# A change to a kernel

A Trainium2 kernel in raw Bass. Each change is traced through the code before it is run; then its result is given, and at the end why.

## The inputs

From the reference program:

~~~python
kernel_name = 'mk_xattn_ffn_d2_seqx_r8_3b5448'
~~~

The reference program's inputs, by name, type and shape:

~~~text
x: float32 [4, 256, 512]
ctx_4096: float32 [4, 1601, 512]
L0_xattn_Wq_d: float32 [512, 64]
L0_xattn_W_qk: float32 [64, 512]
L0_xattn_Wkv_d: float32 [512, 32]
L0_xattn_Wv_u: float32 [32, 512]
L0_ffn_weight_q: int32 [512, 512]
L0_ffn_scale: float32 [512, 4]
L0_ffn_zero_point: float32 [512, 4]
L0_ffn_bias: float32 [512]
L1_xattn_Wq: float32 [1536, 512]
L1_xattn_Wk: float32 [384, 512]
L1_xattn_Wv: float32 [384, 512]
L1_xattn_Wo: float32 [512, 1536]
L1_ffn_W: float32 [512, 512]
L1_ffn_b: float32 [512]
L1_ffn_A: float32 [512, 32]
L1_ffn_Bmat: float32 [32, 512]
L1_ffn_LiMEs: float32 [8, 32]
~~~

## The kernel

This version passes the check below. Parts that the changes do not touch are left out, as marked.

~~~python
from contextlib import ExitStack
import concourse.bass as bass
from concourse import mybir
F32 = mybir.dt.float32
F32R = mybir.dt.float32r
I32 = mybir.dt.int32
ALU = mybir.AluOpType
ACT = mybir.ActivationFunctionType
AX = mybir.AxisListType.X
ds = bass.ds
P = 128
BANK = 512
B, T, D = 4, 256, 512
NC = 1601
DC = D // P
TT = T // P
EPS = 1e-5
H0, HD0, LQ = 16, 32, 64
S0 = float(HD0) ** -0.5
H1, KV1, HD1 = 16, 4, 96
S1 = float(HD1) ** -0.5
G = 4
NG = H0 // G
GC = G * T
QT = GC // P
R, NE = 32, 8
ONE = 1
# ... lines 28 to 33 left out
    def __init__(self, engine, sem, per, b=0):
        self.engine, self.sem, self.n = engine, sem, 0
# ... lines 36 to 39 left out
    def link(self, ins):
        self.mark(ins)
        self.engine.wait_ge(self.sem, self.base + self.n)
def layernorm(dve, chain, out, x, st, mv, v, t, u, y, pause=lambda: None):
# ... lines 44 to 51 left out
    for _ in range(3):
# ... lines 53 to 63 left out
def build(nc, A, out):
    q_scr = nc.dram_tensor("q_scr", (B, NG, 2, HD1, GC), F32, kind="Internal").ap()
    x_scr = nc.dram_tensor("x_scr", (B, P, TT * D), F32, kind="Internal").ap()
    lt_scr = nc.dram_tensor("lt_scr", (B, P, DC * T), F32, kind="Internal").ap()
    y_scr = nc.dram_tensor("y_scr", (B, P, TT * D), F32, kind="Internal").ap()
    z_scr = nc.dram_tensor("z_scr", (B, R, T), F32, kind="Internal").ap()
    with ExitStack() as ctx:
        ident = ctx.enter_context(nc.sbuf_tensor("ident", [P, P], F32))
        ps = ctx.enter_context(nc.psum_tensor("ps", [P, 8 * BANK], F32))
# ... lines 73 to 84 left out
def latent_attention_and_ffn(nc, A, ident, ps, ln, q_scr, x_scr, lt_scr, wkvh, wkvl, wo_scr, w1_scr):
    NP = 4
    rows = [BANK, BANK, BANK, NC - 3 * BANK]
    KT = -(-NC // P)
    last_rows = NC - (KT - 1) * P
    keys = [P] * (KT - 1) + [last_rows]
    cuts = widths(NC, 4)
    NI = QT * len(cuts)
    HW = HD0 + 1
    STEPS_F = 2 * LN_STEPS + NG * (1 + TT * 2 - 1) + 2
    with ExitStack() as ctx:
        def sb(name, shape, dt=F32):
            return ctx.enter_context(nc.sbuf_tensor(name, shape, dt))
# ... lines 98 to 100 left out
        def counted(name):
            in_loop.append(sem(name))
            return in_loop[-1]
# ... lines 104 to 110 left out
        wqk = sb("wqk", [LQ, H0, 3 * HD0])
        wkv = sb("wkv", [P, DC, 3 * HD0])
        wvu = sb("wvu", [P, NG * 2, 2, HW])
        w0T = sb("w0T", [P, DC, D])
# ... lines 115 to 127 stand in the diff
        ast = sb("ast", [HD1 + 1, H0 * T], F32R)
        pr = sb("pr", [P, 2, GC])
        osb = sb("osb", [P, BANK])
# ... lines 131 to 133 left out
        tmp = sb("tmp", [P, TT, G * HD0])
        qst = sb("qst", [HD1, 2, 2, BANK], F32R)
        const = sem("const")
# ... lines 137 to 140 left out
        w1_st, wo_st = sem("w_1_stored"), [sem("w_o_stored0"), sem("w_o_stored1")]
        xa_in, x_in = counted("xa_in"), counted("x_in")
        ctx_in = [counted("ctx_in0"), counted("ctx_in1")]
# ... lines 144 to 149 stand in the diff
        ahi, alo = counted("a_hi"), counted("a_lo")
        mx_mm, mx_done, mxr_done = counted("max_scores"), counted("max_part"), counted("max_ready")
        row_mm, row_done = counted("max_turned"), counted("max_row")
        s_mm, exp_done, av_mm, o_done = counted("scores"), counted("probs"), counted("values"), counted("o_copied")
        bd_mm, post_done = counted("o_turned"), counted("x_attended")
        ffn_mm, ffn_done = counted("ffn_product"), counted("ffn_added")
        q_mm, qhi, qlo = counted("q_product"), counted("q_hi"), counted("q_lo")
        q_st = [counted("q_stored0"), counted("q_stored1")]
        x1_st = counted("x1_stored")
        step_a, step_f = counted("dve_step_a"), counted("dve_step_f")
# ... lines 160 to 163 left out
        T_O = T_1 + DC
# ... lines 165 to 167 left out
        wo_rows = wqn[:, :, :].rearrange("p a n -> p (a n)").rearrange("p (a n) -> p a n", n=H1 * HD1)
        wo_out = qst[:, :, :, :].rearrange("p j a n -> p j (a n)").bitcast(F32)
        def bank(i, n=BANK):
# ... lines 171 to 177 stand in the diff
        def max_cut(g, i):
            if g == 0:
                return i % QT, i // QT, first_cuts[i // QT], i % 4
# ... lines 181 to 185 left out
        def _(sp):
            for r in range(3):
                sp.dma_start(wkv[:, :, r * HD0:(r + 1) * HD0],
                             A["L0_xattn_Wkv_d"].rearrange("(c p) n -> p c n", p=P)).then_inc(w_lat, 16)
            def load(b):
                for p in range(NP):
                    sp.wait_ge(ctx_tp, ONE + b * 16 + 4 * max(p - 1, 0))
                    r0 = p * BANK
                    if rows[p] == BANK:
                        src = A["ctx_4096"][ds(b, 1), r0:r0 + BANK, :].rearrange("o (a p) d -> p (o a) d", p=P)
                        sp.dma_start(cnat[:, p % 2, :, :], src).then_inc(ctx_in[p % 2], 16)
                    else:
                        src = A["ctx_4096"][ds(b, 1), r0:r0 + rows[p], :].rearrange("o p d -> p (o d)")
                        sp.dma_start(cnat[0:rows[p], p % 2, 0, :], src).then_inc(ctx_in[p % 2], 16)
# ... lines 200 to 204 left out
            def store_q(e):
                for hp in range(8):
                    sp.wait_ge(qhi, ONE + e * 8 + hp + 1)
                    sp.wait_ge(qlo, ONE + e * 8 + hp + 1)
                    for part in range(2):
                        dst = q_scr[ds(e, 1), hp // 2, part, :, (hp % 2) * BANK:(hp % 2 + 1) * BANK]
# ... lines 211 to 232 left out
        def _(pool):
            for s in in_loop:
                pool.sem_inc(s, ONE)
            ready = Chain(pool, const, 0)
            ready.link(pool.memset(ident[:, :], 0.0))
            ready.link(pool.affine_select(out=ident[:, :], in_=ident[:, :], compare_op=ALU.not_equal, fill=1.0,
                                          base=0, pattern=[[-1, P]], channel_multiplier=1))
            ready.link(pool.memset(wvu[:, :, :, :], 0.0))
            for h in range(2):
# ... lines 242 to 252 stand in the diff
                if n >= 2:
                    pe.wait_ge(w_ev, n - 1)
                for c in range(DC):
# ... lines 256 to 262 left out
                    elif n < T_O:
                        src = w1_rows[:, n - T_1, c * P:(c + 1) * P]
                    else:
                        src = wo_rows[:, c, (n - T_O) * HD1:(n - T_O + 1) * HD1]
                    tp = pe.transpose(bank(M0 + n % 2)[0:src.shape[1], c * P:(c + 1) * P], src, ident[:, :])
                tp.then_inc(w_tp, 1)
            def turn_ctx(e, p):
# ... lines 270 to 274 left out
                for c in range(DC):
                    for t in range(-(-rows[p] // P)):
                        m = min(P, rows[p] - t * P)
                        tp = pe.transpose(ps[:, c * BANK + t * P:c * BANK + t * P + m],
                                          cnat[0:m, p % 2, t, c * P:(c + 1) * P], ident[0:m, 0:m])
                    tp.then_inc(ctx_tp, 1)
            def c_product(e, p):
                pe.wait_ge(ctxT_a, ONE + e * 8 + 2 * p + 2)
                pe.wait_ge(ctxT_d, ONE + e * 8 + 2 * p + 2)
# ... lines 284 to 289 stand in the diff
                mm.then_inc(c_mm, 1)
            def turn_c(e, p):
                pe.wait_ge(cf_done, ONE + e * 4 + p + 1)
# ... lines 293 to 297 left out
                for t in range(-(-rows[p] // P)):
                    m = min(P, rows[p] - t * P)
                    tp = pe.matmul(bank(M2)[0:m, t * HD0:(t + 1) * HD0], cf[:, t * P:t * P + m],
                                   ident[0:HD0, 0:HD0], start=True, stop=True)
                tp.then_inc(cnat_tp, 1)
            def turn_rows(src, turned):
                for half in range(2):
                    for c in range(2):
                        for t in range(TT):
                            tp = pe.transpose(bank(M0 + half)[:, c * T + t * P:c * T + (t + 1) * P],
# ... lines 308 to 313 left out
            def turn_x(e, k, more):
                pe.wait_ge(xh_done, ONE + e * 2 + k + 1)
                if k == 0:
                    pe.wait_ge(mx_done, ONE + (e + 1) * NG * NI)
# ... lines 318 to 323 left out
            def latent_queries(e):
# ... lines 325 to 327 left out
                for c in range(DC):
                    mm = pe.matmul(bank(M2)[0:LQ, 0:T], wqd[:, c, :], xaT[:, c, :],
                                   start=(c == 0), stop=(c == DC - 1))
                mm.then_inc(cq_mm, 1)
            def queries(e, hp):
# ... lines 333 to 336 left out
                for j in range(2):
                    mm = pe.matmul(bank(M0 + hp % 2)[0:HD1, j * T:(j + 1) * T], wqk[:, 2 * hp + j, :], cq[:, :],
                                   start=True, stop=True)
                mm.then_inc(a_mm, 1)
# ... lines 341 to 353 stand in the diff
                    pe.wait_ge(*((row_done, ONE + e * 8 + 2 * g) if g > 1 else (qlo, ONE + e * 8)))
                elif i == THIRD + 2:
                    pe.wait_ge(post_done, ONE + e * NG + g - 1)
# ... lines 357 to 375 stand in the diff
                if n >= 2:
                    pe.wait_ge(exp_done, ONE + e * NG * KT + n - 1)
                else:
                    pe.wait_ge(mx_done, ONE + e * NG * NI + NI)
                for half in range(2):
# ... lines 381 to 388 stand in the diff
                if kt == 0:
                    pe.wait_ge(o_done, ONE + e * NG + g)
                pe.wait_ge(exp_done, ONE + e * NG * KT + n + 1)
                for half in range(2):
                    mm = pe.matmul(bank(OB)[64 * half:64 * half + 64, :], cv[0:keys[kt], kt, :],
                                   pr[0:keys[kt], n % 2, half * BANK:(half + 1) * BANK],
                                   start=(kt == 0), stop=(kt == KT - 1))
                mm.then_inc(av_mm, 1)
            def raise_values(e, g):
# ... lines 398 to 401 left out
                for t in range(TT):
                    for c in range(2):
                        mm = pe.matmul(bank(M2)[:, (t * 2 + c) * 2 * HW:(t * 2 + c + 1) * 2 * HW],
                                       osb[:, c * T + t * P:c * T + (t + 1) * P],
# ... lines 406 to 408 left out
            def attend(e):
                pe.wait_ge(cst_done, ONE + e * 4 + 4)
# ... lines 411 to 432 stand in the diff
                if e is not None:
                    raise_values(e, NG - 1)
# ... lines 435 to 441 left out
                if e is not None:
# ... lines 443 to 445 left out
                    for t in range(TT):
                        for c in range(DC):
                            mm = pe.matmul(bank(M0 + t), xT[:, c, t * P:(t + 1) * P], w0T[:, c, :],
                                           start=(c == 0), stop=(c == DC - 1))
                        mm.then_inc(ffn_mm, 1)
# ... lines 451 to 468 left out
                    turn_c(f, 3)
                if e is not None:
# ... lines 471 to 485 stand in the diff
                    if e is not None:
                        if hp >= 2:
                            pe.wait_ge(qlo, ONE + e * 8 + hp - 1)
                        for j in range(2):
                            h = 2 * hp + j
                            for c in range(DC):
# ... lines 492 to 499 stand in the diff
                turn_weight(n)
            pe.wait_ge(w_ev, T_O + H1)
# ... lines 502 to 507 left out
        def _(act):
            def copy_weights(first, end):
                for n in range(first, end):
                    src = bank(M0 + n % 2).rearrange("p (c m) -> p c m", c=DC)
                    if T_KV <= n < T_1:
                        act.wait_ge(w_tp, n + 1)
                        act.copy(wkvh[:, :, (n - T_KV) * P:(n - T_KV + 1) * P], src).then_inc(w_hi, 1)
                    elif n % 2 == 0:
# ... lines 516 to 518 left out
                        if n >= T_O:
                            pair = (n - T_O) // 2
                            if pair >= 2:
                                act.wait_ge(wo_st[pair % 2], 16 * (pair // 2))
                            act.copy(wo_out[:, pair % 2, 0:D], bank(M0)[0:HD1, :]).then_inc(w_ev, 1)
                            act.wait_ge(w_ev, n + 2)
                            act.dma_start(wo_scr[pair // 2, :, (pair % 2) * 2 * D:(pair % 2 + 1) * 2 * D],
                                          wo_out[:, pair % 2, :]).then_inc(wo_st[pair % 2], 16)
                        else:
                            act.copy(turned_to(n), src).then_inc(w_ev, 1)
# ... lines 529 to 533 left out
            for r in range(3):
                act.dma_start(wqk[:, :, r * HD0:(r + 1) * HD0],
                              A["L0_xattn_W_qk"].rearrange("l (h e) -> l h e", e=HD0)).then_inc(w_small, 16)
            act.wait_ge(const, 3)
            up = A["L0_xattn_Wv_u"].rearrange("l (g h c e) -> l h g c e", g=NG, h=2, c=2)
            for h in range(2):
                for c in range(2):
                    act.dma_start(wvu[64 * h:64 * h + HD0, c:2 * NG:2, h, 0:HD0], up[:, h, :, c, :])\
# ... lines 542 to 544 left out
            def turned_ctx(e, p):
                for c in (0, 2):
                    act.wait_ge(ctx_tp, ONE + e * 16 + 4 * p + c + 1)
                    act.wait_ge(c_mm, ONE + e * 4 + p)
                    act.copy(cT[:, c, 0:rows[p]], bank(c, rows[p])).then_inc(ctxT_a, 1)
            def copy_c(e, p):
                act.wait_ge(c_mm, ONE + e * 4 + p + 1)
# ... lines 552 to 567 stand in the diff
                act.copy(ast[0:HD1, hp * BANK:(hp + 1) * BANK], bank(M0 + hp % 2)[0:HD1, :]).then_inc(ahi, 1)
            def rows_of(e, g):
                for half in range(2):
                    act.wait_ge(row_mm, ONE + e * 8 + 2 * g + half + 1)
                    act.mul(ast[HD1:HD1 + 1, g * GC + half * BANK:g * GC + (half + 1) * BANK],
                            bank(row_bank(g, half))[HD1:HD1 + 1, :], -1.0).then_inc(row_done, 1)
            def attend(e):
                for g in range(NG):
                    for kt in range(KT):
# ... lines 577 to 579 left out
                        act.activation(pr[0:keys[kt], n % 2, :],
                                       ps[0:keys[kt], (n % 2) * 2 * BANK:((n % 2) * 2 + 2) * BANK],
# ... lines 582 to 586 left out
                    act.copy(osb[:, :], bank(OB)).then_inc(o_done, 1)
            def between(e, f):
# ... lines 589 to 593 left out
                    turned_ctx(f, 1)
                if e is not None:
                    turned_x(e, 0)
# ... lines 597 to 603 stand in the diff
                        copy_queries(f, hp)
                    copy_c(f, 2)
                    for hp in range(4, 8):
# ... lines 607 to 613 stand in the diff
                    act.wait_ge(xT_d, ONE + e * 2 + 2)
                    act.wait_ge(xT_a, ONE + e * 2 + 2)
                    act.wait_ge(step_f, ONE + (e + 1) * STEPS_F)
                    act.dma_start(x_scr[ds(e, 1), :, :].rearrange("o p n -> p (o n)"),
                                  x[:, :, :].rearrange("p a b -> p (a b)")).then_inc(x1_st, 16)
                    act.dma_start(lt_scr[ds(e, 1), :, :].rearrange("o p n -> p (o n)"),
                                  xT[:, :, :].rearrange("p a b -> p (a b)")).then_inc(x1_st, 16)
                if e is not None:
                    for hp in range(8):
# ... lines 623 to 626 left out
                        act.copy(qst[:, hp % 2, 0, :], bank(M0 + hp % 2)[0:HD1, :]).then_inc(qhi, 1)
                elif f is not None:
                    copy_weights(0, T_O)
                    rows_of(f, 0)
            between(None, 0)
            act.wait_ge(w_ev, T_O)
            act.dma_start(w1_scr, w1_out[:, :, :].rearrange("p a b -> p (a b)")).then_inc(w1_st, 16)
            copy_weights(T_O, T_O + H1)
# ... lines 635 to 642 left out
        def _(dve):
            def copy_weights(first, end):
                for n in range(first, end):
                    src = bank(M0 + n % 2).rearrange("p (c m) -> p c m", c=DC)
                    if T_KV <= n < T_1:
                        cols = slice((n - T_KV) * P, (n - T_KV + 1) * P)
# ... lines 649 to 651 left out
                    elif n % 2:
                        dve.wait_ge(w_tp, n + 1)
                        dve.wait_ge(w_ev, n)
                        if n >= T_O:
                            pair = (n - T_O) // 2
                            if pair >= 2:
                                dve.wait_ge(wo_st[pair % 2], 16 * (pair // 2))
# ... lines 659 to 665 stand in the diff
                for i in range(DC):
                    last = dve.tensor_scalar(w0n[:, o, i * P:(i + 1) * P], w0i[:, o, i * P:(i + 1) * P],
                                             w0z[:, o, i:i + 1], w0s[:, o, i:i + 1], ALU.subtract, ALU.mult)
                if o == DC - 1:
                    last.then_inc(w_deq, 1)
            def turned_ctx(e, p):
                for c in (1, 3):
                    dve.wait_ge(ctx_tp, ONE + e * 16 + 4 * p + c + 1)
                    dve.wait_ge(c_mm, ONE + e * 4 + p)
                    dve.tensor_copy(cT[:, c, 0:rows[p]], bank(c, rows[p])).then_inc(ctxT_d, 1)
            def split_c(e, p):
                lo = cst[HD0:2 * HD0, p * BANK:p * BANK + rows[p]]
                dve.wait_ge(cf_done, ONE + e * 4 + p + 1)
                dve.tensor_tensor(lo, bank(OB)[HD0:2 * HD0, 0:rows[p]], lo, ALU.subtract).then_inc(cst_done, 1)
            def turned_c(e, p):
                dve.wait_ge(cnat_tp, ONE + e * 4 + p + 1)
                nt, m = -(-rows[p] // P), min(P, rows[p])
                dve.tensor_copy(cv[0:m, 4 * p:4 * p + nt, 0:HD0],
                                bank(M2)[0:m, 0:nt * HD0].rearrange("p (t e) -> p t e", e=HD0)).then_inc(cv_done, 1)
# ... lines 685 to 689 left out
                    .then_inc(xah_done, 1)
            def normalise(chain, e, k, pause):
# ... lines 692 to 707 stand in the diff
                dve.wait_ge(ahi, ONE + e * 8 + hp + 1)
                dve.tensor_tensor(lo, bank(M0 + hp % 2)[2 * HD0:3 * HD0, :], lo, ALU.subtract).then_inc(alo, 1)
            def max_part(e, g, i):
                n = g * NI + i
                if i == 0:
                    dve.wait_ge(mxr_done, ONE + e * NG + g)
                dve.wait_ge(mx_mm, ONE + e * NG * NI + n + 1)
                j, ch, (_, k, _), at = max_cut(g, i)
                dve.reduce_max(pm[:, j, ch:ch + 1], bank(at)[:, 0:k], AX).then_inc(mx_done, 1)
            def max_all(e, g):
                dve.wait_ge(mx_done, ONE + e * NG * NI + (g + 1) * NI)
                dve.wait_ge(row_mm, ONE + e * 8 + 2 * g)
                dve.reduce_max(mx[:, :], pm[:, :, :], AX).then_inc(mxr_done, 1)
            def attended(chain, e, g):
# ... lines 722 to 726 left out
                chain.link(dve.reciprocal(rec[:, :], bank(M2)[:, 0:TT * G * HW]
                                          .rearrange("p (n e) -> p n e", e=HW)[:, :, HD0]))
                for t in range(TT):
                    xs = x[:, t, g * P:(g + 1) * P].rearrange("p (h c e) -> p c h e", h=2, c=2)
                    tm = tmp[:, t, :].rearrange("p (c h e) -> p c h e", c=2, h=2)
                    chain.link(dve.tensor_tensor(tm, o[:, t, :, :, 0:HD0],
                                                 r[:, t].broadcast_to([P, 2, 2, HD0]), ALU.mult))
# ... lines 734 to 738 left out
            def attend(chain, e):
                for g in range(NG):
                    items = iter(range(NI if g + 1 < NG else 0))
                    def fill(n):
                        for _ in range(n):
                            i = next(items, None)
                            if i is not None:
                                max_part(e, g + 1, i)
                    for kt in range(KT):
                        if kt + 1 < KT:
# ... lines 749 to 756 stand in the diff
                parts = iter(range(3))
                def latent_keys():
                    part = next(parts, None) if f is not None else None
# ... lines 760 to 770 left out
                for _ in range(3):
                    latent_keys()
                if e is not None:
                    turned_x(e, 0)
# ... lines 775 to 777 left out
                if e is not None:
                    for t in range(TT):
                        dve.wait_ge(ffn_mm, ONE + e * TT + t + 1)
# ... lines 781 to 784 left out
                def next_queries():
                    hp = next(pairs, None)
                    if hp is not None and f is not None:
                        split_queries(f, hp)
# ... lines 789 to 795 stand in the diff
                    next_queries()
                if f is not None:
                    split_c(f, 2)
                    for hp in range(4, 8):
                        split_queries(f, hp)
                if f is not None:
# ... lines 802 to 808 stand in the diff
                items = iter(range(NI if f is not None else 0))
                def fill(n):
                    for _ in range(n):
                        i = next(items, None)
                        if i is not None:
                            max_part(f, 0, i)
# ... lines 815 to 821 stand in the diff
                    fill(6)
                    if hp == 6 and f is not None:
# ... lines 824 to 832 left out
            copy_weights(T_O, T_O + H1)
# ... lines 834 to 840 left out
def grouped_attention(nc, A, ident, ps, ln, q_scr, x_scr, lt_scr, y_scr, z_scr, wkvh, wkvl, wo_scr, w1_scr, h8all,
# ... lines 842 to 845 left out
    rows = [T] * 6 + [NC - 5 * T]
    NK = T + NC
    KT = -(-NK // P)
    keys = [P] * (KT - 1) + [NK - (KT - 1) * P]
    cuts = widths(NK, 4)
    NI = QT * len(cuts)
    RING = (KV1 - 1) * NI + KV1 * (1 + TT * G)
    XW = rows[-1] + 1
    with ExitStack() as ctx:
        def sb(name, shape, dt=F32):
            return ctx.enter_context(nc.sbuf_tensor(name, shape, dt))
# ... lines 857 to 859 left out
        def counted(name):
            in_loop.append(sem(name))
            return in_loop[-1]
# ... lines 863 to 866 left out
        qh = sb("qh", [HD1 + 1, 2, GC], F32R)
        ql = sb("ql", [HD1, 2, GC], F32R)
# ... lines 869 to 871 left out
        xT = sb("xT1", [P, DC, T])
        x = sb("x1", [P, TT, D])
        o = sb("o1", [P, GC])
# ... lines 875 to 881 left out
        zb = sb("zb", [R, T])
        one = sb("one", [HD1 + 1, 2])
        w_small, const = sem("w_small1"), sem("const1")
        wo_in = counted("wo_in")
        x_in, piece_in = counted("x1_in"), [counted("piece_in0"), counted("piece_in1")]
        q_in = [counted("q_in0"), counted("q_in1")]
        tp, xh_done, xl_done = counted("piece_turned"), counted("piece_hi"), counted("piece_lo")
        k_mm, khi, klo, v_mm, vhi, v_done = counted("k_product"), counted("k_hi"), counted("k_lo"), counted("v_product"), counted("v_hi"), counted("v_lo")
        mx_mm, mx_done = counted("first_max_scores1"), counted("first_max_part1")
        ring_mm, ring_done, mxr_done = counted("ring_product"), counted("ring_read"), counted("max_ready1")
        row_mm, row_done = counted("max_turned1"), counted("max_row1")
        s_mm, phi, exp_done = counted("scores1"), counted("probs_hi"), counted("probs1")
        plo = counted("probs_lo")
        av_mm, o_done = counted("values1"), counted("o_copied1")
        n_done, xT_tp, xT_a, xT_d = counted("x_normal"), counted("x_turned1"), counted("xT1_by_act"), counted("xT1_by_dve")
        z_mm, z_done, h8_mm, h8_done = counted("z_product"), counted("z_copied"), counted("h8_product"), counted("h8_kept")
        dl_mm, dl_done, h_mm, h_done = counted("dl_product"), counted("dl_kept"), counted("h_product"), counted("h_added")
        y_st, z_st = counted("y_stored"), counted("z_stored")
        step = counted("dve_step1")
        block = ctx.enter_context(nc.Block())
        OB, M0 = 4, 6
        def bank(i, n=BANK):
            return ps[:, i * BANK:i * BANK + n]
        lt = nat[:, LAT % 2, :, :].rearrange("p a d -> p (a d)")[:, 0:DC * T].rearrange("p (c m) -> p c m", c=DC)
# ... lines 906 to 908 left out
        ph, pl = parts[:, 0, :, 0:GC], parts[:, 1, :, 0:GC]
# ... lines 910 to 929 left out
        def _(sp):
            with sp.Fori(0, B) as b:
# ... lines 932 to 939 left out
                for p in range(NP):
# ... lines 941 to 950 left out
                    else:
# ... lines 952 to 954 left out
                        if rows[p] > n2:
                            src = A["ctx_4096"][ds(b, 1), r0 + n2:r0 + rows[p], :].rearrange("o p d -> p (o d)")
                            sp.dma_start(nat[0:rows[p] - n2, p % 2, 2, :], src).then_inc(piece_in[p % 2], 16)
# ... lines 958 to 974 left out
        def _(pool):
            for s in in_loop:
                pool.sem_inc(s, ONE)
            ready = Chain(pool, const, 0)
# ... lines 979 to 992 left out
        def _(pe):
# ... lines 994 to 1027 left out
            def first_max(e, p, j):
# ... lines 1029 to 1038 left out
                pe.matmul(bank(j % 4)[:, 0:k], qh[0:HD1, 0, j * P:(j + 1) * P], kh[0:HD1, 0, p * T:p * T + k],
                          start=True, stop=True).then_inc(mx_mm, 1)
            def values_of(e, p):
                items = iter(range(QT))
                def fill():
                    j = next(items, None)
                    if j is not None:
                        first_max(e, p, j)
                for t in range(-(-rows[p] // P)):
# ... lines 1048 to 1061 left out
                    three(bank(M0 + i % 2)[0:m, 0:W],
                          lambda l, c: (xh, xl)[l][:, p % 2, c, t * P:t * P + m],
                          lambda r, c: (wkvh, wkvl)[r][:, c, W:2 * W], fill).then_inc(v_mm, 1)
                for _ in range(QT):
                    fill()
            def ring_item(e, kind, kv, i):
                n = ring[kind, kv, i]
                at = bank(M0 + n % 2)
# ... lines 1070 to 1101 left out
            def scores(e, kv, kt, fill):
                n = kv * KT + kt
                if kt == 0:
                    pe.wait_ge(row_done, ONE + e * 2 * KV1 + 2 * kv + 2)
                if n >= 2:
                    pe.wait_ge(exp_done, ONE + e * KV1 * KT * 2 + 2 * (n - 1))
                k0, m = kt * P, keys[kt]
                for half in range(2):
                    out = bank((n % 2) * 2 + half)[0:m, :]
                    cols = slice(half * BANK, (half + 1) * BANK)
                    pe.matmul(out, kh[:, kv, k0:k0 + m], qh[:, kv % 2, cols], start=True, stop=False)
                    pe.matmul(out, kl[:, kv, k0:k0 + m], qh[0:HD1, kv % 2, cols], start=False, stop=False)
                    mm = pe.matmul(out, kh[0:HD1, kv, k0:k0 + m], ql[:, kv % 2, cols], start=False, stop=True)
                    mm.then_inc(s_mm, 1)
                    if half == 0:
                        fill()
# ... lines 1118 to 1132 left out
            def attend(e):
                pe.wait_ge(klo, ONE + (e + 1) * NP * KV1)
                pe.wait_ge(mx_done, ONE + (e + 1) * NP * QT)
                for kv in range(KV1):
                    items = iter(beside(kv))
                    def fill():
                        item = next(items, None)
                        if item:
                            ring_item(e, *item)
# ... lines 1142 to 1162 left out
            def forward(e, f, step):
# ... lines 1164 to 1183 left out
                if step == 2:
                    pe.wait_ge(z_done, ONE + e + 1)
                    pe.matmul(bank(M0)[:, 0:NE], zb[:, 1:T:2], liT[:, :], start=True, stop=True).then_inc(dl_mm, 1)
            def between(e, f):
# ... lines 1188 to 1193 left out
                for p in range(NP):
                    if p == NP - 1 and e is None:
                        pe.wait_ge(const, 2)
# ... lines 1197 to 1215 left out
            pe.wait_ge(const, 5)
# ... lines 1217 to 1224 left out
        def _(act):
            def piece_hi(e, p):
# ... lines 1227 to 1231 left out
                act.copy(xh[:, p % 2, :, 0:rows[p]], lt if p == LAT else turned(rows[p])).then_inc(xh_done, 1)
            def keys_hi(e, p, kv):
                i, n, c0 = p * KV1 + kv, rows[p] + rows[p] % 2, p * T
                act.wait_ge(k_mm, ONE + e * NP * KV1 + i + 1)
                act.copy(kh[0:HD1, kv, c0:c0 + n], bank(OB + i % 2)[0:HD1, 0:n]).then_inc(khi, 1)
# ... lines 1237 to 1274 left out
            def forward(e, step):
                if step == 1:
                    act.wait_ge(z_mm, ONE + e + 1)
                    act.wait_ge(z_st, ONE + e * 16)
                    act.copy(zb[:, :], bank(M0)[0:R, 0:T]).then_inc(z_done, 1)
# ... lines 1280 to 1284 left out
            def between(e, f):
                if f is not None:
                    piece_hi(f, 0)
                for p in range(NP):
# ... lines 1289 to 1297 left out
                    if p == 1 and e is not None:
                        act.wait_ge(xT_tp, ONE + e * 2 + 1)
                        act.copy(xT[:, 0:2, :], bank(M0).rearrange("p (c m) -> p c m", c=2)).then_inc(xT_a, 1)
# ... lines 1301 to 1313 left out
        def _(dve):
# ... lines 1315 to 1330 left out
            def first_max(e, p):
                for j in range(QT):
# ... lines 1333 to 1336 left out
                    dve.wait_ge(mx_mm, ONE + e * NP * QT + p * QT + j + 1)
                    dve.reduce_max(pm[:, j, p:p + 1], bank(j % 4)[:, 0:rows[p]], AX).then_inc(mx_done, 1)
# ... lines 1339 to 1342 left out
            def max_all(e, kv):
                if kv == 0:
                    dve.wait_ge(mx_done, ONE + (e + 1) * NP * QT)
                else:
                    dve.wait_ge(ring_done, ONE + e * RING + ring["max", kv, NI - 1] + 1)
                dve.wait_ge(row_mm, ONE + e * 2 * KV1 + 2 * kv)
                dve.reduce_max(mx[:, :], pm[:, :, 0:(NP if kv == 0 else len(cuts))], AX).then_inc(mxr_done, 1)
            def ring_item(e, kind, kv, i):
                n = ring[kind, kv, i]
                at = bank(M0 + n % 2)
# ... lines 1353 to 1358 left out
                if kind == "out":
                    before = ring["out", kv, i - TT] if i >= TT else ring["sum", kv, 0]
                    dve.wait_ge(ring_done, ONE + e * RING + before + 1)
# ... lines 1362 to 1364 left out
                if kind == "max":
                    j, ch = i // len(cuts), i % len(cuts)
# ... lines 1367 to 1373 left out
            def attend(e):
                for kv in range(KV1):
                    items = iter(beside(kv))
                    def fill(n):
                        for _ in range(n):
                            item = next(items, None)
                            if item:
                                ring_item(e, *item)
# ... lines 1382 to 1408 left out
            def between(chain, e, f):
# ... lines 1410 to 1418 left out
                for p in range(NP):
# ... lines 1420 to 1438 left out
                    if p == 1 and e is not None:
                        dve.wait_ge(xT_tp, ONE + e * 2 + 2)
                        dve.tensor_copy(xT[:, 2:4, :], bank(M0 + 1).rearrange("p (c m) -> p c m", c=2)).then_inc(xT_d, 1)
# ... lines 1442 to 1447 left out
def mixture(nc, A, ident, ps, y_scr, z_scr, h8all, dlall, out):
    NA = B * NE
    with ExitStack() as ctx:
        def sb(name, shape, dt=F32):
            return ctx.enter_context(nc.sbuf_tensor(name, shape, dt))
# ... lines 1453 to 1472 left out
        y_in, z_in, w_in, const = sem("y_in"), sem("z_in"), sem("w_in"), sem("const2")
# ... lines 1474 to 1477 left out
        def bank(i, n=BANK):
            return ps[:, i * BANK:i * BANK + n]
        @block.sync
        def _(sp):
# ... lines 1482 to 1492 left out
        def _(pool):
            pool.memset(ones[:, :], 1.0).then_inc(const, 1)
            pool.memset(zp[R:R + 1, :, :], 1.0).then_inc(const, 1)
        @block.tensor
        def _(pe):
            pe.wait_ge(const, 2)
# ... lines 1499 to 1517 left out
        def _(act):
# ... lines 1519 to 1523 left out
        def _(dve):
# ... lines 1525 to 1593 left out
~~~

## The check

Each version is built for the chip and then run in the instruction-level simulator with its race detector on. The run must end, and the outputs must be finite and agree with the reference within bounds. A version can fail by a data race, a semaphore race, a deadlock, NaN or inf, wrong values, a read of memory that it has not written, or a refusal by the build. The simulator fills memory that was never written with NaN and refuses most reads of bytes that still belong to an earlier tile.

## Change 1, to the kernel above

~~~diff
--- before.py
+++ after.py
@@ -115,13 +115,14 @@
         wqT = sb("wqT", [P, DC, H1 * HD1])
         xa = sb("xa", [P, TT, D])
         xah = sb("xah", [P, TT, D])
-        xaT = sb("xaT", [P, DC, T])
         x = sb("x", [P, TT, D])
         xh = sb("xh", [P, TT, D])
         xT = sb("xT", [P, DC, T])
+        xaT = xT
         cnat = sb("cnat", [P, 2, 4, D])
         cT = sb("cT", [P, DC, BANK])
         cst = sb("cst", [HD1 + 1, NC + 1], F32R)
+        cmx = sb("cmx", [2 * HD0, NC + 1], F32R)
         cf = sb("cf", [HD0, BANK])
         cv = sb("cv", [P, KT, 64])
         cq = sb("cq", [LQ, T])
@@ -144,6 +145,7 @@
         ctx_tp, c_mm, cnat_tp = counted("ctx_turned"), counted("c_product"), counted("c_turned")
         ctxT_a, ctxT_d = counted("ctxT_by_act"), counted("ctxT_by_dve")
         cf_done, cst_done, cv_done = counted("c_copied"), counted("c_split"), counted("cv_copied")
+        cmx_done = counted("c_copied_for_max")
         xah_done, xaT_tp, xaT_a, xaT_d = counted("xa_ready"), counted("xa_turned"), counted("xaT_by_act"), counted("xaT_by_dve")
         xh_done, xT_tp, xT_a, xT_d = counted("xh_ready"), counted("x_turned"), counted("xT_by_act"), counted("xT_by_dve")
         cq_mm, cq_done, a_mm = counted("cq_product"), counted("cq_copied"), counted("a_product")
@@ -171,7 +173,7 @@
             return ps[:, i * BANK:i * BANK + n]
         OB, M0, M2 = 4, 5, 7
         first_cuts = [(p * BANK, rows[p], rows[p] + rows[p] % 2) for p in range(NP)]
-        THIRD = 5
+        THIRD = 6
         max_bank = [i % 2 if i < THIRD else (i - THIRD) % 3 for i in range(NI)]
         def row_bank(g, half):
             return (OB, M2)[half] if g == 0 else M0 + half
@@ -242,11 +244,12 @@
                 ready.link(pool.memset(wvu[64 * h + HD0:64 * h + HW, :, h, HD0:HW], 1.0))
             ready.link(pool.memset(cst[HD1:HD1 + 1, :].bitcast(F32), 1.0))
             ready.link(pool.memset(cst[0:HD1, NC:NC + 1].bitcast(F32), 0.0))
+            ready.link(pool.memset(cmx[:, NC:NC + 1].bitcast(F32), 0.0))
             ready.link(pool.memset(cv[:, :, HD0:64], 0.0))
             ready.link(pool.memset(cv[:, :, HD0:HW], 1.0))
         @block.tensor
         def _(pe):
-            pe.wait_ge(const, 9)
+            pe.wait_ge(const, 10)
             def turn_weight(n):
                 if n in (0, T_0, T_KV, T_1, T_O):
                     pe.wait_ge(*{0: (w_q, 16), T_0: (w_deq, 1), T_KV: (w_kv, 48), T_1: (w_1, 16), T_O: (w_o, 64)}[n])
@@ -284,6 +287,7 @@
                 if p == 0:
                     pe.wait_ge(o_done, ONE + e * NG)
                 pe.wait_ge(cst_done, ONE + e * 4 + p)
+                pe.wait_ge(cmx_done, ONE + e * 4 + p)
                 for c in range(DC):
                     mm = pe.matmul(bank(OB)[0:HD1, 0:rows[p]], wkv[:, c, :], cT[:, c, 0:rows[p]],
                                    start=(c == 0), stop=(c == DC - 1))
@@ -341,13 +345,14 @@
             def max_item(e, g, i):
                 n = g * NI + i
                 j, ch, (k0, _, k), at = max_cut(g, i)
+                rows = slice((i % 2) * HD0, (i % 2 + 1) * HD0)
                 if g == 0:
                     if i == 0:
                         pe.wait_ge(alo, ONE + e * 8 + 8)
                         pe.wait_ge(ctxT_a, ONE + e * 8 + 8)
                         pe.wait_ge(ctxT_d, ONE + e * 8 + 8)
                     if j == 0:
-                        pe.wait_ge(cst_done, ONE + e * 4 + ch + 1)
+                        pe.wait_ge(cmx_done, ONE + e * 4 + ch + 1)
                     if i >= 4:
                         pe.wait_ge(mx_done, ONE + e * NG * NI + i - 3)
                 elif i < 2:
@@ -357,19 +362,20 @@
                 else:
                     before = max(k for k in range(i) if max_bank[k] == max_bank[i])
                     pe.wait_ge(mx_done, ONE + e * NG * NI + g * NI + before + 1)
-                pe.matmul(bank(at)[:, 0:k], ast[0:HD1, g * GC + j * P:g * GC + (j + 1) * P],
-                          cst[0:HD1, k0:k0 + k], start=True, stop=True).then_inc(mx_mm, 1)
+                pe.matmul(bank(at)[:, 0:k], ast[rows, g * GC + j * P:g * GC + (j + 1) * P],
+                          cmx[rows, k0:k0 + k], start=True, stop=True).then_inc(mx_mm, 1)
             def max_rows(e, g):
                 pe.wait_ge(mxr_done, ONE + e * NG + g + 1)
                 if g == 0:
                     pe.wait_ge(cst_done, ONE + e * 4 + 4)
+                    pe.wait_ge(cmx_done, ONE + e * 4 + 4)
                     pe.wait_ge(cv_done, ONE + e * 4 + 4)
                 for half in range(2):
                     for j in range(4):
                         mm = pe.matmul(bank(row_bank(g, half))[HD1:HD1 + 1, j * P:(j + 1) * P],
                                        mx[:, 4 * half + j:4 * half + j + 1], ident[:, :], start=True, stop=True)
                     mm.then_inc(row_mm, 1)
-            def scores(e, g, kt, fill):
+            def scores(e, g, kt):
                 n = g * KT + kt
                 if kt == 0:
                     pe.wait_ge(row_done, ONE + e * 8 + 2 * g + 2)
@@ -381,8 +387,6 @@
                     mm = pe.matmul(ps[0:keys[kt], ((n % 2) * 2 + half) * BANK:((n % 2) * 2 + half + 1) * BANK],
                                    cst[0:HD1 + 1, kt * P:kt * P + keys[kt]],
                                    ast[:, g * GC + half * BANK:g * GC + (half + 1) * BANK], start=True, stop=True)
-                    if half == 0:
-                        fill()
                 mm.then_inc(s_mm, 1)
             def values(e, g, kt):
                 n = g * KT + kt
@@ -411,22 +415,22 @@
                 pe.wait_ge(cv_done, ONE + e * 4 + 4)
                 for g in range(NG):
                     items = iter(range(NI if g + 1 < NG else 0))
-                    def fill():
-                        i = next(items, None)
-                        if i is not None:
-                            max_item(e, g + 1, i)
-                    scores(e, g, 0, lambda: None)
+                    def pair():
+                        for i in (next(items, None), next(items, None)):
+                            if i is not None:
+                                max_item(e, g + 1, i)
+                    scores(e, g, 0)
                     for kt in range(KT):
                         if kt + 1 < KT:
-                            scores(e, g, kt + 1, fill)
-                            fill()
+                            scores(e, g, kt + 1)
+                            pair()
                         if g + 1 < NG and kt == KT - 2:
                             max_rows(e, g + 1)
                         if kt == 1 and g > 0:
                             raise_values(e, g - 1)
                         values(e, g, kt)
-                        if kt < KT - 2:
-                            fill()
+                        if kt % 2 == 0:
+                            pair()
             def between(e, f):
                 if f is not None:
                     turn_ctx(f, 0)
@@ -471,15 +475,14 @@
                     pe.wait_ge(xT_a, ONE + e * 2 + 2)
                     pe.wait_ge(xT_d, ONE + e * 2 + 2)
                 items = iter(range(NI if f is not None else 0))
-                def fill():
-                    i = next(items, None)
-                    if i is not None:
-                        max_item(f, 0, i)
+                def pair():
+                    for i in (next(items, None), next(items, None)):
+                        if i is not None:
+                            max_item(f, 0, i)
                 if e is None:
                     for n in range(T_O):
                         turn_weight(n)
-                        for _ in range(2 if n < NI - T_O else 1):
-                            fill()
+                        pair()
                 for hp in range(8):
                     if hp == 7 and f is not None:
                         max_rows(f, 0)
@@ -492,8 +495,8 @@
                                 mm = pe.matmul(bank(M0 + hp % 2)[0:HD1, j * T:(j + 1) * T],
                                                wqT[:, c, h * HD1:(h + 1) * HD1], xT[:, c, :],
                                                start=(c == 0), stop=(c == DC - 1))
-                                if c != 1:
-                                    fill()
+                                if j * DC + c in (1, 3, 5):
+                                    pair()
                         mm.then_inc(q_mm, 1)
             between(None, 0)
             for n in range(T_O, T_O + H1):
@@ -552,16 +555,20 @@
                 act.copy(cst[0:HD1, p * BANK:p * BANK + rows[p]], bank(OB)[0:HD1, 0:rows[p]])
                 act.wait_ge(cnat_tp, ONE + e * 4 + p)
                 act.copy(cf[:, 0:rows[p]], bank(OB)[0:HD0, 0:rows[p]]).then_inc(cf_done, 1)
-            def turned_xa(e):
+                act.copy(cmx[:, p * BANK:p * BANK + rows[p]], bank(OB)[0:2 * HD0, 0:rows[p]]).then_inc(cmx_done, 1)
+            def turned_xa(e, before):
                 act.wait_ge(xaT_tp, ONE + e * 2 + 1)
-                act.wait_ge(cq_mm, ONE + e)
+                if before is not None:
+                    act.wait_ge(ffn_mm, ONE + before * TT + TT)
                 act.copy(xaT[:, 0:2, :], bank(M0).rearrange("p (c m) -> p c m", c=2)).then_inc(xaT_a, 1)
-            def turned_x(e, k):
+            def turned_x(e, k, after=None):
                 act.wait_ge(xT_tp, ONE + e * 4 + 2 * k + 1)
                 if k == 0:
                     act.wait_ge(x1_st, ONE + e * 32)
                 else:
                     act.wait_ge(ffn_mm, ONE + e * TT + TT)
+                    if after is not None:
+                        act.wait_ge(cq_mm, ONE + after + 1)
                 act.copy(xT[:, 0:2, :], bank(M0).rearrange("p (c m) -> p c m", c=2)).then_inc(xT_a, 1)
             def copy_queries(e, hp):
                 act.wait_ge(a_mm, ONE + e * 8 + hp + 1)
@@ -597,7 +604,7 @@
                 if f is not None:
                     copy_c(f, 1)
                     turned_ctx(f, 2)
-                    turned_xa(f)
+                    turned_xa(f, e)
                     act.wait_ge(cq_mm, ONE + f + 1)
                     act.copy(cq[:, :], bank(M2)[0:LQ, 0:T]).then_inc(cq_done, 1)
                     for hp in range(4):
@@ -607,7 +614,7 @@
                         copy_queries(f, hp)
                     turned_ctx(f, 3)
                 if e is not None:
-                    turned_x(e, 1)
+                    turned_x(e, 1, f)
                 if f is not None:
                     copy_c(f, 3)
                 if e is not None:
@@ -659,7 +666,7 @@
                             dve.tensor_copy(wo_out[:, pair % 2, D:2 * D], bank(M0 + 1)[0:HD1, :]).then_inc(w_ev, 1)
                         else:
                             dve.tensor_copy(turned_to(n), src).then_inc(w_ev, 1)
-            dve.wait_ge(const, 9)
+            dve.wait_ge(const, 10)
             def dequantise(o):
                 if o == 0:
                     dve.wait_ge(w_0, 48)
@@ -692,16 +699,19 @@
                 dve.wait_ge(xT_tp, ONE + e * 4 + 2 * k)
                 layernorm(dve, chain, xh, x, ln["st"], ln["mv"], ln["v"], ln["t"], ln["u"], ln["y"], pause)\
                     .then_inc(xh_done, 1)
-            def turned_xa(e):
+            def turned_xa(e, before):
                 dve.wait_ge(xaT_tp, ONE + e * 2 + 2)
-                dve.wait_ge(cq_mm, ONE + e)
+                if before is not None:
+                    dve.wait_ge(ffn_mm, ONE + before * TT + TT)
                 dve.tensor_copy(xaT[:, 2:4, :], bank(M0 + 1).rearrange("p (c m) -> p c m", c=2)).then_inc(xaT_d, 1)
-            def turned_x(e, k):
+            def turned_x(e, k, after=None):
                 dve.wait_ge(xT_tp, ONE + e * 4 + 2 * k + 2)
                 if k == 0:
                     dve.wait_ge(x1_st, ONE + e * 32)
                 else:
                     dve.wait_ge(ffn_mm, ONE + e * TT + TT)
+                    if after is not None:
+                        dve.wait_ge(cq_mm, ONE + after + 1)
                 dve.tensor_copy(xT[:, 2:4, :], bank(M0 + 1).rearrange("p (c m) -> p c m", c=2)).then_inc(xT_d, 1)
             def split_queries(e, hp):
                 lo = ast[2 * HD0:3 * HD0, hp * BANK:(hp + 1) * BANK]
@@ -749,8 +759,8 @@
                             fill(2)
                         if kt == 1 and g > 0:
                             attended(chain, e, g - 1)
-                        if kt < KT - 2:
-                            fill(1)
+                        if kt % 2 == 0:
+                            fill(2)
                         if g + 1 < NG and kt == KT - 2:
                             max_all(e, g + 1)
             def between(chain, e, f):
@@ -789,7 +799,7 @@
                 if f is not None:
                     turned_ctx(f, 2)
                     turned_c(f, 1)
-                    turned_xa(f)
+                    turned_xa(f, e)
                 if e is not None:
                     normalise(chain, e, 1, next_queries)
                 for _ in range(4):
@@ -802,7 +812,7 @@
                     turned_ctx(f, 3)
                     turned_c(f, 2)
                 if e is not None:
-                    turned_x(e, 1)
+                    turned_x(e, 1, f)
                 if f is not None:
                     split_c(f, 3)
                     turned_c(f, 3)
@@ -815,7 +825,7 @@
                 if e is None:
                     for n in range(T_O):
                         copy_weights(n, n + 1)
-                        fill(2 if n < NI - T_O else 1)
+                        fill(2)
                         if n < T_0 and n % 3 == 1:
                             dequantise(n // 3)
                 for hp in range(8):
~~~

### Trace

1. Hunks, in order.
   - `xaT = xT` drops one [P, DC, T] buffer. `cmx` [64, 1602] F32R is new.
   - Semaphore `cmx_done` is new. `THIRD` goes 5 to 6 (banks of the max items for g > 0).
   - Pool zeroes the last column of `cmx`; PE and DVE wait `const` 10.
   - `c_product` gains a wait on `cmx_done`.
   - `max_item` uses K = 32 rows, 0:32 or 32:64, of `ast` and `cmx`. `max_rows` gains a wait.
   - `scores` loses `fill`; PE `attend` and `between` issue items in pairs.
   - ACT `copy_c` gains a copy from bank OB to `cmx`. `turned_xa` and `turned_x` on ACT and DVE change their waits.
   - DVE fill counts change.

2. Constants. The chain gives: ident memset 1, affine_select 2, `wvu` memset 3, the two `wvu` ones 4 and 5, `cst` 6 and 7, new `cmx` 8, `cv` 9 and 10. The wait for 10 matches, and ACT's `const, 3` still means the `wvu` memset. Pool writes column 1601; ACT writes `p * BANK : p * BANK + rows[p]`, at most column 1600. These are disjoint. The last cut of `first_cuts` is (1536, 65, 66), so it reads columns 1536 to 1601, all written. `reduce_max` takes the 65.

3. Meaning of the product. `wkv` is filled three times with the same 32 columns, so OB holds c on partitions 0-31, 32-63 and 64-95. `cmx` is the rounded c on both its 32-row halves. `ast` is high on rows 0-63, since `split_queries` alters only 64:96. Each item therefore gives high times high. That is a slightly rough maximum, but it is only the shift of the softmax, common to a query's numerator and denominator. It closes as harmless to the values. The local `rows` slice is inside `max_item` alone, and no list lookup there uses that name.

4. Row tiles. Items i and i+1 now lie in different row groups and may run together; the Trainium skill (PSUM page) says two row tiles may not write one bank at once. For g = 0 the banks are i % 4, so neighbours differ, and item 4 waits for the read of item 0. For g > 0, `max_bank` is 0,1,0,1,0,1 and then 0,1,2,0,1,2. Item 5 is bank 1, item 6 bank 0, item 7 bank 1, item 8 bank 2, item 9 bank 0. Item 9 (rows 32:64) waits for `mx_done` of item 6, and item 6 waits for item 4. Operands both start at 0 or both at 32. The banks stay apart.

5. Counts in attend. NI = 8 x 4 = 32 with four cuts, KT = 13. On PE, kt 0 issues items 0-3, kt 1 issues 4-5 and then `raise_values`, kt 2 issues 6-9. Item 8, the first in the third bank, waits for `post_done`, after `raise_values` is already queued. On DVE, kt 0 fills 0-3, kt 1 fills 4-5 and then `attended`, kt 2 fills 6-9. The two orders agree. By kt = 11 there have been 24 + 12 = 36 slots, at least 32, before `max_rows` and `max_all`. No cycle appears.

6. Counts in between. With e given, three pairs per hp match DVE `fill(6)`; by hp 7 PE has had 42 slots, and DVE runs `max_all` after 42. With e None, a pair follows each `turn_weight(n)` and DVE fills 2 after each copy, finishing at n = 15. Item 2n+1 needs the read of item 2n-3, which DVE does at n-2. This closes too.

7. Does sharing `xT` lose data? In `between(e, f)`, k = 0 of `xT` is read by the FFN products. `turned_xa(f, e)` then waits `ffn_mm, ONE + before * TT + TT` on both engines, so all those reads are over. The queries of c read the buffer, and `turned_x(e, 1, f)` waits `cq_mm, ONE + after + 1`. The next `turned_x(e, 0)` waits `x1_st`, so the stored copy has left before `turned_xa` on the same engine. For that write against the earlier query products, `xT_tp` comes from later PE transposes, and matmuls finish in program order. With f None there is no c product to wait for. The alias holds.

8. Does `cmx` get overwritten early? `copy_c(f, 0)` waits `c_mm`, and that product follows every max item of the batch before on PE. Readers wait `cmx_done, ONE + e * 4 + ch + 1` at j == 0. Bank OB is not rewritten before the new copy, by the added `cmx_done, ONE + e * 4 + p` in `c_product`. These are ordered.

9. The new read of OB beside its neighbours. ACT now does: copy to `cst[0:HD1]`, then `act.copy(cf...).then_inc(cf_done, 1)`, and then `act.copy(cmx[...], bank(OB)[0:2 * HD0, 0:rows[p]]).then_inc(cmx_done, 1)`. DVE `split_c` is released by `dve.wait_ge(cf_done, ONE + e * 4 + p + 1)` and reads `bank(OB)[HD0:2 * HD0, 0:rows[p]]`. Is anything between the two?
   - Before the change the `cf` copy was ACT's last read of OB in the slice, so `cf_done` meant that ACT had left the bank.
   - Now, for p = 0, `cf_done` = 1 + 1 starts DVE on OB partitions 32-63, and ACT starts its copy of partitions 0-63 of the same bank at the same count.
   - `split_c` has no wait for `cmx_done`, and ACT has no wait for `cst_done` before the copy. Only PE waits for both.
   
   So ACT and DVE both read bank OB, quadrant 1, unordered. The bytes are only read, so it is no ordinary data conflict. The Trainium skill (PSUM page) says that ScalarE read with VectorE read on one bank and quadrant raises a collision, and that hardware does not arbitrate. Other shared reads here (`ahi` before `split_queries`) are handed over by a semaphore; this one is not.

10. Does it occur on every schedule? For p = 0, DVE may be held by other work when `cf_done` rises. But the pair recurs for p = 0 to 3 and every batch, each copy up to 512 elements long, and DVE usually stands at `split_c` waiting for the count. An overlap is likely, and no edge forbids it in any case.

11. Space. `cmx` takes 1602 x 4 = 6408 bytes and `xaT` gives back 4096, so growth is 2312 bytes per partition. Buffers in omitted lines keep the total from being formed. No fault is shown there.

12. Weighing. Alias, counts, pad column, banks of the items and constants all close. What remains is the ACT read of OB after `cf_done` against the DVE read in `split_c`, a PSUM bank conflict first possible in batch 0, piece 0. The forecast is a refusal by the race check for that conflict; the doubt is whether the check counts two reads.

Verdict before the run: it fails with a data race (chance of passing: 27 in 100).

### Result

The version failed with a data race.

~~~text
PsumBankConflict: PSUM bank conflict (core 0): DVE READ(ps) and the earlier Activation READ(ps) both use PSUM bank 4, partitions 32-63, and nothing orders them: the earlier instruction is Activation instruction #14 and engine DVE is only synchronized with Activation instructions through #13.
Prior Instruction I-2855 : ACT TensorCopy out=[dt.float32r@cmx_set:[[1602, 64], [1, 512]]] in=[dt.float32@ps_set+2048:[[4096, 64], [1, 512]]]  update:S[c_copied_for_max]++1
Current Instruction I-3748 : DVE TensorTensor wait:S[c_copied]>=2 out=[dt.float32r@cst_set+51264:[[1602, 32], [1, 512]]] in=[dt.float32@ps_set+133120:[[4096, 32], [1, 512]], dt.float32r@cst_set+51264:[[1602, 32], [1, 512]]] op=AluOpType.subtract  update:S[c_split]++1
~~~

## Trying a fix

Step 9 of the trace found this fault. DVE instruction I-3748 is `split_c`, released by `c_copied` >= 2. It meets ACT I-2855, instruction #14, the `cmx` copy, on bank 4, partitions 32-63. `cf_done` must again mark ACT's last OB read, so the `cmx` copy goes first.

~~~diff
--- before.py
+++ after.py
@@ -555,6 +555,6 @@
                 act.copy(cst[0:HD1, p * BANK:p * BANK + rows[p]], bank(OB)[0:HD1, 0:rows[p]])
                 act.wait_ge(cnat_tp, ONE + e * 4 + p)
+                act.copy(cmx[:, p * BANK:p * BANK + rows[p]], bank(OB)[0:2 * HD0, 0:rows[p]]).then_inc(cmx_done, 1)
                 act.copy(cf[:, 0:rows[p]], bank(OB)[0:HD0, 0:rows[p]]).then_inc(cf_done, 1)
-                act.copy(cmx[:, p * BANK:p * BANK + rows[p]], bank(OB)[0:2 * HD0, 0:rows[p]]).then_inc(cmx_done, 1)
             def turned_xa(e, before):
                 act.wait_ge(xaT_tp, ONE + e * 2 + 1)
~~~

ACT finishes in order, so `cf_done` now covers all three reads of OB, and `split_c` starts after them. No count changes. `cmx_done` rises before the `cf` read, but `c_product` and `max_rows` also wait for `cst_done`, which follows `cf_done`, so OB is not rewritten early. The remaining risk is a second fault hidden behind the first, in the shared `xT` or in the row tiles of the item pairs; the printed edges seem to cover both. Chance of passing: 82 in 100.

The patched version passed the check.

The run confirms that the reordered pair leaves no unordered access to the bank; the patched version was not run on a chip. The patch cures the fault with no new wait. `turn_c`, which needs only `cf`, now waits for the `cmx` copy too. A wait for `cmx_done` in `split_c` was another place. The alias and the paired items were not tested alone.

## Why change 1 failed

The deciding rule is the Trainium skill's PSUM page: two engines on one bank and 32-partition quadrant collide, reads against reads included. Before the change the `cf` copy was ACT's last read of OB in `copy_c`, so `cf_done` handed over the whole bank.

A chip would be harmed where the reads overlap: the page measured ScalarE read with VectorE read raising `PSUM_COLLISION` and returning mostly wrong data.

The trace in hindsight. The forecast was right, and step 9 decided the case. Among the recounts that hold are the ten `const` increments of step 2, the 36 slots by kt = 11 of step 5, the 42 by hp 7 of step 6, and the 6408 - 4096 = 2312 bytes of step 11.

Step 4 rests on left-out lines for the bank of items with g > 0, step 5 on the unseen `widths`, and step 6 on the unseen `T_1` in `T_O = T_1 + DC` and the unseen place of DVE's `max_all`. The result settles the doubt in step 12: the check does count two reads. The alias of step 7 and the paired items of steps 4 to 6 stand in the patched version, which passes.

To carry over. When an instruction that reads or writes a PSUM bank is added after the one whose semaphore hands that bank to another engine, check whether the other engine's wait still covers the last access. On trn2 two reads of one bank and quadrant by ScalarE and VectorE need an order as much as a write does.
